# A change to a kernel

A Trainium2 kernel in raw Bass. Each change is traced through the code before it is run; then its result is given, and at the end why.

## The inputs

From the reference program:

~~~python
kernel_name = 'mk_xattn_ffn_d2_seqx_r4_64b215'
~~~

The reference program's inputs, by name, type and shape:

~~~text
x: float32 [4, 512, 512]
ctx_2048: float32 [4, 512, 512]
mask_1xSxS2_ff0: float32 [1, 512, 512]
L0_xattn_w: float32 [512]
L0_xattn_u: float32 [512]
L0_ffn_centroids: float32 [16, 512]
L0_ffn_gate_bias: float32 [16]
L0_ffn_wg_s: float32 [512, 512]
L0_ffn_wu_s: float32 [512, 512]
L0_ffn_wd_s: float32 [512, 512]
L0_ffn_wg: float32 [16, 512, 256]
L0_ffn_wu: float32 [16, 512, 256]
L0_ffn_wd: float32 [16, 256, 512]
L1_xattn_Wq: float32 [512, 2048]
L1_xattn_bq: float32 [2048]
L1_xattn_Wk: float32 [512, 512]
L1_xattn_bk: float32 [512]
L1_xattn_Wv: float32 [512, 512]
L1_xattn_bv: float32 [512]
L1_xattn_Wo: float32 [2048, 512]
L1_xattn_qn_w: float32 [128]
L1_xattn_kn_w: float32 [128]
L1_ffn_w_fc: float32 [2048, 512]
L1_ffn_w_proj: float32 [512, 2048]
~~~

## The kernel

This version passes the check below. Parts that the changes do not touch are left out, as marked.

~~~python
from contextlib import ExitStack
import concourse.bass as bass
from concourse import mybir
F32 = mybir.dt.float32
BF16 = mybir.dt.bfloat16
I32 = mybir.dt.int32
U32 = mybir.dt.uint32
ALU = mybir.AluOpType
ACT = mybir.ActivationFunctionType
AX = mybir.AxisListType
P = 128
B, S, C = 4, 512, 512
TOK = B * S
NT = TOK // P
TPB = S // P
KC = C // P
LN_EPS = 1e-5
E_ROUTED = 16
F_EXP = 256
FC = F_EXP // P
SHARED_RATIO = 0.1
NH, NKV, HD = 16, 4, 128
GROUP = NH // NKV
RMS_EPS = 1e-6
# ... lines 25 to 30 stand in the diff
    def mark(self, ins):
        ins.then_inc(self.sem, 1)
        self.n += 1
    def wait(self):
        self.eng.wait_ge(self.sem, self.base + self.n)
class Names:
    def __init__(self, nc, stack, stage):
        self.nc, self.stack, self.stage, self.sems = nc, stack, stage, []
        stack.callback(self.clear)
    def clear(self):
        self.nc.clear_and_free_semaphores(self.sems)
        self.nc.all_engine_barrier()
    def sb(self, name, shape, dt):
        return self.stack.enter_context(self.nc.sbuf_tensor(f"{self.stage}_{name}", shape, dt))
    def ps(self, name, shape, dt):
        return self.stack.enter_context(self.nc.psum_tensor(f"{self.stage}_{name}", shape, dt))
    def sem(self, name):
        self.sems.append(self.nc.alloc_semaphore(f"{self.stage}_{name}"))
        return self.sems[-1]
def stage_setup(nc, ident, ident_bf, time_row):
    made = nc.alloc_semaphore("setup_made")
    with nc.Block() as block:
        @block.gpsimd
        def _(pool):
            pool.memset(ident[:, :], 0.0).then_inc(made, 1)
            pool.memset(ident_bf[:, :], 0.0).then_inc(made, 1)
            pool.wait_ge(made, 2)
            for m in (ident, ident_bf):
                pool.affine_select(out=m[:, :], in_=m[:, :], compare_op=ALU.not_equal, fill=1.0, base=0,
                                   pattern=[[-1, P]], channel_multiplier=1).then_inc(made, 1)
            pool.iota(time_row[:, :], [[1, S]], base=0, channel_multiplier=0,
                      allow_small_or_imprecise_dtypes=True).then_inc(made, 1)
            pool.wait_ge(made, 5)
def ln_stats(dve, sem, root_ready, X, stats, mv, rstd, start=0):
# ... lines 65 to 70 left out
    dve.tensor_scalar(rstd[:, :], mv[:, :, 1], LN_EPS, None, ALU.add).then_inc(sem, 1)
    dve.wait_ge(root_ready, 1)
    dve.reciprocal(rstd[:, :], rstd[:, :]).then_inc(sem, 1)
    dve.wait_ge(sem, start + 2 * NT + 2)
def ln_root(act, sem, root_ready, rstd, start=0):
    act.wait_ge(sem, start + 2 * NT + 1)
    act.activation(rstd[:, :], rstd[:, :], ACT.Sqrt).then_inc(root_ready, 1)
def stage_wkv(nc, X, ctxT, ident, time_row, x, ctx_t, wu_cols, w_row):
    ctxT_hi, ctxT_lo = ctxT
    with ExitStack() as stack:
        m = Names(nc, stack, "wkv")
        cols = m.sb("cols", [P, 2, KC], F32)
        cw, cu = cols[:, 0, :], cols[:, 1, :]
        wrow = m.sb("wrow", [1, C], F32)
        nwrow = m.sb("nwrow", [1, C], F32)
        wpos = m.sb("wpos", [P, KC], F32)
        upos = m.sb("upos", [P, KC], F32)
        wneg = m.sb("wneg", [P, KC], F32)
        bias_state = m.sb("bias_state", [P, KC], F32)
        bias_now = m.sb("bias_now", [P, KC], F32)
        decay = m.sb("decay", [P, KC], F32)
        stats = m.sb("stats", [P, NT, 6], F32)
# ... lines 93 to 99 stand in the diff
        f_now = [m.sb(f"f_now{j}", [P, S], F32) for j in range(2)]
        s_scan = [m.sb(f"s_scan{j}", [P, S + 1], F32) for j in range(2)]
        q_scan = [m.sb(f"q_scan{j}", [P, S + 1], F32) for j in range(2)]
        num = [m.sb(f"num{j}", [P, S], F32) for j in range(2)]
        den = [m.sb(f"den{j}", [P, S], F32) for j in range(2)]
        y = [m.sb(f"y{j}", [P, S], F32) for j in range(2)]
        pk = [m.ps(f"pk{j}", [P, S], F32) for j in range(2)]
# ... lines 107 to 113 stand in the diff
        root_ready = m.sem("root_ready")
        xn_ready = m.sem("xn_ready")
        k_ready = m.sem("k_ready")
        g_ready = m.sem("g_ready")
        hi_ready = m.sem("hi_ready")
        fst_ready = m.sem("fst_ready")
        fnow_ready = m.sem("fnow_ready")
        scan_done = m.sem("scan_done")
        nd_done = m.sem("nd_done")
        rec_done = m.sem("rec_done")
        v_free = m.sem("v_free")
# ... lines 125 to 130 stand in the diff
                sp.dma_start(cols[:, :, :], wu_cols).then_inc(par_loaded, 16)
                sp.dma_start(wrow[:, :], w_row).then_inc(par_loaded, 16)
                for b in range(B):
                    sp.dma_start(X[:, b * TPB:(b + 1) * TPB, :],
# ... lines 135 to 145 stand in the diff
                dve.tensor_scalar(wneg[:, :], cw, 0.0, None, ALU.min).then_inc(par, 1)
                dve.tensor_scalar(nwrow[:, :], wrow[:, :], 0.0, -1.0, ALU.max, ALU.mult).then_inc(par, 1)
                dve.wait_ge(par, 4)
                dve.tensor_tensor(bias_now[:, :], cu, upos[:, :], ALU.subtract).then_inc(par, 1)
                dve.tensor_tensor(bias_state[:, :], wpos[:, :], upos[:, :], ALU.add).then_inc(par, 1)
                dve.wait_ge(par, 6)
                dve.tensor_scalar(bias_state[:, :], bias_state[:, :], -1.0, None, ALU.mult).then_inc(par, 1)
                for j in range(2):
                    dve.memset(s_scan[j][:, 0:1], 0.0).then_inc(par, 1)
                    dve.memset(q_scan[j][:, 0:1], 0.0).then_inc(par, 1)
# ... lines 156 to 238 stand in the diff
    mv = m.sb("mv", [P, NT, 2], F32)
    rstd = m.sb("rstd", [P, NT], F32)
    xn = [m.sb(f"xn{j}", [P, C], F32) for j in range(2)]
    xf = [m.sb(f"xf{j}", [P, KC, P], F32) for j in range(2)]
    pt = [m.ps(f"pt{j}", [P, KC, P], F32) for j in range(2)]
    pl = [m.ps(f"pl{j}", [P, E_ROUTED], F32) for j in range(2)] if router else None
    stat = m.sem("stat")
    root_ready = m.sem("root_ready")
    xn_ready = m.sem("xn_ready")
    pt_ready = m.sem("pt_ready")
    xf_ready = m.sem("xf_ready")
    lo_ready = m.sem("lo_ready")
    logit_ready = m.sem("logit_ready")
    aff_ready = m.sem("aff_ready")
    row_hi = m.sem("row_hi")
    row_lo = m.sem("row_lo")
    def vector(dve):
        ln_stats(dve, stat, root_ready, X, stats, mv, rstd)
        with dve.Fori(0, NT // 2) as i:
            for j in range(2):
# ... lines 259 to 262 left out
                dve.tensor_scalar(xn[j][:, :], X[:, t, :], mv[:, t, 0:1], rstd[:, bass.ds(t, 1)],
                                  ALU.subtract, ALU.mult).then_inc(xn_ready, 1)
    def tensor(pe):
# ... lines 266 to 268 left out
        with pe.Fori(0, NT // 2) as i:
            for j in range(2):
                t = 2 * i + j
                pe.wait_ge(xn_ready, t + 1)
                pe.wait_ge(xf_ready, t + 1)
                for k in range(KC):
                    ins = pe.transpose(pt[j][:, k, :], xn[j][:, k * P:(k + 1) * P], ident[:, :])
# ... lines 276 to 283 left out
    def scalar(act):
# ... lines 285 to 290 left out
        with act.Fori(0, NT // 2) as i:
            for j in range(2):
                t = 2 * i + j
                if router:
                    act.wait_ge(xn_ready, t + 1)
                    act.activation(router[2][:, t, 0:C], xn[j][:, :], ACT.Copy).then_inc(row_hi, 1)
# ... lines 297 to 300 left out
                act.activation(xnT_hi[:, :, bass.ds(t * P, P)], pt[j][:, :, :], ACT.Copy)
                act.activation(xf[j][:, :, :], pt[j][:, :, :], ACT.Copy).then_inc(xf_ready, 1)
# ... lines 303 to 305 left out
    def gpsimd(pool):
# ... lines 307 to 309 left out
        with pool.Fori(0, NT // 2) as i:
            for j in range(2):
                t = 2 * i + j
                if router:
                    pool.wait_ge(row_hi, t + 1)
                    pool.tensor_tensor(router[2][:, t, C:], xn[j][:, :], router[2][:, t, 0:C],
                                       ALU.subtract).then_inc(row_lo, 1)
                pool.wait_ge(xf_ready, t + 1 + LEAD)
                pool.tensor_tensor(xnT_lo[:, :, bass.ds(t * P, P)], xf[j][:, :, :],
                                   xnT_hi[:, :, bass.ds(t * P, P)], ALU.subtract).then_inc(lo_ready, 1)
    return vector, tensor, scalar, gpsimd, aff_ready
SLOTS = 256
SUB = SLOTS // P
# ... lines 323 to 325 left out
def stage_route(nc, X, xnT, rows, share, slot, w_rows, ident, centroids, gate_bias):
    with ExitStack() as stack:
# ... lines 328 to 330 left out
        bias = m.sb("bias", [P, E_ROUTED], F32)
# ... lines 332 to 339 left out
        earlier = m.sb("earlier", [P, P], BF16)
# ... lines 341 to 345 left out
        before = m.sb("before", [P, NT + 1, E_ROUTED], F32)
# ... lines 347 to 360 left out
        step = m.sem("step")
        both_ready = m.sem("both_ready")
        count_ready = m.sem("count_ready")
        vector, tensor, scalar, gpsimd, aff_ready = ln_transpose(m, X, xnT, ident, (cent, aff, rows))
        with nc.Block() as block:
            @block.sync
            def _(sp):
                sp.dma_start(cent[:, :, :], centroids).then_inc(loaded, 16)
                sp.dma_start(bias[:, :], gate_bias).then_inc(loaded, 16)
                sp.wait_ge(loaded, 32)
            @block.tensor
            def _(pe):
# ... lines 373 to 378 left out
                pe.matmul(p_rank[:, :], earlier[:, :], both[:, :], start=True, stop=True).then_inc(count_ready, 1)
# ... lines 380 to 383 left out
            def _(pool):
# ... lines 385 to 391 left out
                pool.memset(earlier[:, :], 1.0).then_inc(made, 1)
                pool.wait_ge(made, 5)
                pool.affine_select(out=earlier[:, :], in_=earlier[:, :], compare_op=ALU.is_gt, fill=0.0, base=0,
# ... lines 395 to 397 left out
            def _(dve):
                dve.memset(before[:, 0, :], 0.0).then_inc(step, 1)
                dve.memset(one_row[:, :], 1.0).then_inc(step, 1)
                vector(dve)
                done = Steps(dve, step)
# ... lines 403 to 406 left out
                done.mark(dve.tensor_tensor(biased[:, :, :], aff[:, :, :],
                                            bias[:, :].unsqueeze(1).to_broadcast(wide), ALU.add))
# ... lines 409 to 417 left out
                for k in range(2):
                    done.mark(dve.tensor_tensor(hot[k][:, :, :], expert_no[:, :, :],
                                                top_f[:, :, k:k + 1].to_broadcast(wide), ALU.is_equal))
                done.wait()
                dve.tensor_tensor(both[:, :], hot[0][:, :, :].rearrange("p t e -> p (t e)"),
                                  hot[1][:, :, :].rearrange("p t e -> p (t e)"), ALU.add).then_inc(both_ready, 1)
                for k in range(2):
                    done.mark(dve.tensor_tensor(picked[k][:, :, :], aff[:, :, :], hot[k][:, :, :], ALU.mult))
                done.wait()
                for k in range(2):
                    done.mark(dve.tensor_reduce(share[k][:, :], picked[k][:, :, :], AX.X, ALU.add))
                done.wait()
                done.mark(dve.tensor_tensor(total[:, :], share[0][:, :], share[1][:, :], ALU.add))
                done.wait()
                done.mark(dve.tensor_scalar(total[:, :], total[:, :], 1e-9, None, ALU.add))
                done.wait()
                done.mark(dve.reciprocal(total[:, :], total[:, :]))
                done.wait()
                for k in range(2):
                    done.mark(dve.tensor_tensor(share[k][:, :], share[k][:, :], total[:, :], ALU.mult))
                dve.wait_ge(count_ready, 2)
                for t in range(NT):
                    done.wait()
                    done.mark(dve.tensor_tensor(before[:, t + 1, :], before[:, t, :], p_count[:, t, :], ALU.add))
                done.wait()
                done.mark(dve.tensor_scalar(filled[:, :], before[:, NT, :], SLOTS - 1.0, None, ALU.add))
# ... lines 444 to 451 left out
                done.mark(dve.tensor_tensor_scan(tiles_end[:, :], one_row[:, :], tiles[:, :], 0.0, ALU.mult, ALU.add))
                done.wait()
                done.mark(dve.tensor_tensor(base[:, :], tiles_end[:, :], tiles[:, :], ALU.subtract))
                done.wait()
                done.mark(dve.tensor_scalar(base[:, :], base[:, :], float(SLOTS), None, ALU.mult))
                done.mark(dve.tensor_tensor(place[:, :, :], p_rank[:, :].rearrange("p (t e) -> p t e", e=E_ROUTED),
                                            before[:, 0:NT, :], ALU.add))
                done.wait()
                done.mark(dve.tensor_tensor(place[:, :, :], place[:, :, :],
                                            base[:, :].unsqueeze(1).to_broadcast(wide), ALU.add))
                done.wait()
                for k in range(2):
                    done.mark(dve.tensor_tensor(picked[k][:, :, :], place[:, :, :], hot[k][:, :, :], ALU.mult))
                done.wait()
                for k in range(2):
                    done.mark(dve.tensor_reduce(slot_f[k][:, :], picked[k][:, :, :], AX.X, ALU.add))
# ... lines 468 to 470 left out
                done.mark(dve.tensor_tensor(passed[:, :, :], tile_no[:, :, :], tiles_end[:, :].unsqueeze(1)
                                            .to_broadcast([P, TILES_R, E_ROUTED]), ALU.is_ge))
                done.wait()
                done.mark(dve.tensor_reduce(owner[:, :], passed[:, :, :], AX.X, ALU.add))
                done.wait()
                done.mark(dve.tensor_scalar(owner[:, :], owner[:, :], E_ROUTED - 1.0, float(P), ALU.min, ALU.mult))
                done.wait()
                done.mark(dve.tensor_tensor(owner[:, :], owner[:, :], row_no[:, :], ALU.add))
# ... lines 479 to 489 left out
def stage_shared(nc, X, xnT, rows, slot, slot_rows, w_gate_up, w_down):
# ... lines 491 to 493 left out
    with ExitStack() as stack:
# ... lines 495 to 505 left out
        py = [m.ps(f"py{i}", [P, C], F32) for i in range(4)]
# ... lines 507 to 512 left out
        g_ready = m.sem("g_ready")
        hid_ready = m.sem("hid_ready")
        hi_ready = m.sem("hi_ready")
        lo_ready = m.sem("lo_ready")
        y_ready = m.sem("y_ready")
        y_added = m.sem("y_added")
        scattered = m.sem("scattered")
        with nc.Block() as block:
# ... lines 521 to 527 left out
            def _(pool):
                pool.sem_inc(w_ready, 1)
                with pool.Fori(0, n_exp // 2) as e2:
                    for j in range(2):
                        e = 2 * e2 + j
                        pool.wait_ge(w_loaded, 32 * e + 32)
                        pool.wait_ge(y_ready, 4 * NG * (e + 1))
# ... lines 535 to 538 left out
                        pool.tensor_tensor(gu[j][1][:, :, :], gu_f[:, :, :], gu[j][0][:, :, :],
                                           ALU.subtract).then_inc(w_ready, 1)
                        pool.tensor_tensor(dn[j][1][:, :, :], dn_f[:, :, :], dn[j][0][:, :, :],
                                           ALU.subtract).then_inc(w_ready, 1)
# ... lines 543 to 548 left out
            def _(pe):
                pe.sem_inc(y_ready, Y_LEAD)
                with pe.Fori(0, n_exp // 2) as e2:
                    for j in range(2):
                        with pe.Fori(0, NG) as g:
                            n = (2 * e2 + j) * NG + g
                            pe.wait_ge(w_ready, 2 * (2 * e2 + j) + 3)
                            for f in range(FC):
                                for which, bank, ready in ((0, pg, pg_ready), (1, pu, pu_ready)):
                                    pe.wait_ge((g_ready, hid_ready)[which], FC * n + f + 1)
# ... lines 559 to 565 left out
                                    ins.then_inc(ready, 1)
                            for f in range(FC):
                                pe.wait_ge(lo_ready, FC * n + f + 1)
                                for i in range(4):
# ... lines 570 to 575 left out
                                    if f == FC - 1:
                                        ins.then_inc(y_ready, 1)
            @block.scalar
            def _(act):
                act.preload_act_table(ACT.Silu)
                act.sem_inc(g_ready, LEAD)
                with act.Fori(0, n_exp * NG) as n:
                    for f in range(FC):
                        act.wait_ge(pg_ready, FC * n + f + 1)
                        act.wait_ge(hid_ready, FC * n + f + 1)
                        act.activation(act_g[f][:, :], pg[f][:, :], ACT.Silu).then_inc(g_ready, 1)
                        act.wait_ge(hid_ready, FC * n + f + 1 + LEAD)
                        act.wait_ge(y_ready, 4 * n + Y_LEAD)
                        act.activation(hid_hi[f][:, :], hid[f][:, :], ACT.Copy).then_inc(hi_ready, 1)
            @block.vector
            def _(dve):
                dve.sem_inc(hid_ready, LEAD)
                dve.sem_inc(y_added, 4)
                with dve.Fori(0, n_exp) as e:
                    with dve.Fori(0, NG) as g:
                        n = e * NG + g
                        for f in range(FC):
                            dve.wait_ge(g_ready, FC * n + f + 1 + LEAD)
                            dve.wait_ge(pu_ready, FC * n + f + 1)
                            dve.tensor_tensor(hid[f][:, :], act_g[f][:, :], pu[f][:, :], ALU.mult).then_inc(hid_ready, 1)
                            dve.wait_ge(hi_ready, FC * n + f + 1)
                            dve.tensor_tensor(hid_lo[f][:, :], hid[f][:, :], hid_hi[f][:, :],
                                              ALU.subtract).then_inc(lo_ready, 1)
                        for i in range(4):
                            dve.wait_ge(y_ready, 4 * n + i + 1 + Y_LEAD)
                            xt = X[:, 4 * g + i, :]
                            dve.scalar_tensor_tensor(xt, py[i][:, :], SHARED_RATIO, xt,
                                                     ALU.mult, ALU.add).then_inc(y_added, 1)
def stage_routed(nc, slot_rows, slot_out, w_rows, w_table):
    assert TILES_R % 2 == 1
    with ExitStack() as stack:
# ... lines 612 to 625 left out
        py = [m.ps(f"py{s}", [P, C], F32) for s in range(SUB)]
        ident_bf = m.sb("ident", [P, P], BF16)
# ... lines 628 to 642 left out
        g_ready = m.sem("g_ready")
        hid_ready = m.sem("hid_ready")
        hi_ready = m.sem("hi_ready")
        lo_ready = m.sem("lo_ready")
        y_ready = m.sem("y_ready")
# ... lines 648 to 658 left out
        with nc.Block() as block:
# ... lines 660 to 680 left out
            def _(pe):
                pe.sem_inc(t_ready, LEAD)
                pe.sem_inc(pu_ready, 2 * FC)
                pe.sem_inc(y_ready, 2 * SUB)
                pe.wait_ge(made, 2)
                def transposes(i, j):
                    pe.wait_ge(x_loaded[j], 16 * ((i - j) // 2 + 1) if isinstance(i, int) else 8 * (i - j) + 16)
# ... lines 688 to 695 left out
                def gate_up(i, j, f):
# ... lines 697 to 700 left out
                    for which, bank, ready, free in ((0, pg, pg_ready, g_ready), (1, pu, pu_ready, hid_ready)):
# ... lines 702 to 707 left out
                        ins.then_inc(ready, 1)
                def down(i, j):
                    pe.wait_ge(dn_lo, i + 1)
                    for f in range(FC):
                        pe.wait_ge(lo_ready, FC * i + f + 1 + FC)
                        for s in range(SUB):
# ... lines 714 to 720 left out
                            if f == FC - 1:
                                ins.then_inc(y_ready, 1)
# ... lines 723 to 737 left out
            def _(act):
                act.preload_act_table(ACT.Silu)
                act.sem_inc(xt_hi, LEAD)
                act.sem_inc(g_ready, FC)
                def weights(i, j, part):
# ... lines 743 to 745 left out
                    if part == 2:
                        act.wait_ge(y_ready, SUB * i + SUB)
# ... lines 748 to 751 left out
                def x_high(i, j):
                    act.wait_ge(t_ready, i + 1 + LEAD)
                    act.wait_ge(pu_ready, FC * i + FC)
                    act.activation(xT[j][0][:, :, :], pt[0][:, :, :], ACT.Copy).then_inc(xt_hi, 1)
                def silu(i, f):
                    act.wait_ge(pg_ready, FC * i + f + 1)
                    act.wait_ge(hid_ready, FC * i + f + 1)
                    act.activation(act_g[f][:, :], pg[f][:, 0:SLOTS], ACT.Silu).then_inc(g_ready, 1)
                def hidden_high(i, j, f):
                    act.wait_ge(hid_ready, FC * i + f + 1 + FC)
                    act.wait_ge(y_ready, SUB * i + SUB)
                    act.activation(hid_p[j][f][0][:, :], hid[f][:, :], ACT.Copy).then_inc(hi_ready, 1)
# ... lines 764 to 790 left out
            def _(dve):
# ... lines 792 to 801 left out
                def hidden(i, f):
                    dve.wait_ge(g_ready, FC * i + f + 1 + FC)
                    dve.wait_ge(pu_ready, FC * i + f + 1 + 2 * FC)
                    dve.wait_ge(lo_ready, FC * i + f + 1)
                    dve.tensor_tensor(hid[f][:, :], act_g[f][:, :], pu[f][:, 0:SLOTS], ALU.mult).then_inc(hid_ready, 1)
                def hidden_low(i, j, f):
                    dve.wait_ge(hi_ready, FC * i + f + 1)
                    dve.tensor_tensor(hid_p[j][f][1][:, :], hid[f][:, :], hid_p[j][f][0][:, :],
                                      ALU.subtract).then_inc(lo_ready, 1)
                def down_low(i, j):
                    dve.wait_ge(dn_hi, i + 1)
                    dve.tensor_tensor(w[j][1][:, GU:], w_f[j][:, GU:], w[j][0][:, GU:], ALU.subtract).then_inc(dn_lo, 1)
                def copy_out(i, j):
                    for s in range(SUB):
                        dve.wait_ge(y_ready, SUB * i + s + 1 + 2 * SUB)
                        if s == 0:
                            dve.wait_ge(stored[j], 8 * (i - j) + 16)
                        dve.tensor_copy(y[j][:, s, :], py[s][:, :]).then_inc(y_copied, 1)
# ... lines 820 to 844 left out
            def _(pool):
# ... lines 846 to 849 left out
                def fetch(i, j):
                    pool.tensor_copy(row[j][:, :], w_rows[:, bass.ds(i, 1)]).then_inc(row_ready, 1)
# ... lines 852 to 856 left out
                def low(i, j):
                    pool.wait_ge(gu_hi, i + 1)
                    pool.tensor_tensor(w[j][1][:, 0:GU], w_f[j][:, 0:GU], w[j][0][:, 0:GU],
                                       ALU.subtract).then_inc(gu_lo, 1)
# ... lines 861 to 871 left out
def stage_combine(nc, X, share, slot, slot_out):
    DEPTH = 4
    with ExitStack() as stack:
# ... lines 875 to 877 left out
        x_added = m.sem("x_added")
        with nc.Block() as block:
            @block.gpsimd
            def _(pool):
                for t in range(NT):
                    if t >= DEPTH:
                        pool.wait_ge(x_added, 2 * (t - DEPTH + 1))
# ... lines 885 to 889 left out
            def _(dve):
                for t in range(NT):
                    dve.wait_ge(fetched[t % DEPTH], 32 * (t // DEPTH + 1))
                    for k in range(2):
                        if k:
                            dve.wait_ge(x_added, 2 * t + 1)
                        dve.scalar_tensor_tensor(X[:, t, :], y[t % DEPTH][k][:, :], share[k][:, t:t + 1], X[:, t, :],
                                                 ALU.mult, ALU.add).then_inc(x_added, 1)
def stage_kv(nc, ctxT, KT, v_parts, ident, w_kv, bias_kv, kn_w, slot_rows):
    Z_TILES = 4
    KW = NKV * HD
    with ExitStack() as stack:
# ... lines 902 to 904 left out
        bias = m.sb("bias", [P, 2, KW], F32)
# ... lines 906 to 915 left out
        pk = [m.ps(f"pk{j}", [P, KW], F32) for j in range(2)]
# ... lines 917 to 929 left out
        step = m.sem("step")
# ... lines 931 to 940 left out
        with nc.Block() as block:
            @block.sync
            def _(sp):
                for i in range(2):
                    sp.dma_start(w_f[:, i, :, :], w_kv[i]).then_inc(w_loaded, 16)
                sp.dma_start(bias[:, :, :], bias_kv).then_inc(c_loaded, 16)
# ... lines 947 to 963 left out
            def _(pe):
# ... lines 965 to 967 left out
                def project(t, j):
                    for which, bank, ready, free in ((0, pk, pk_ready, kf_ready), (1, pv, pv_ready, vf_ready)):
# ... lines 970 to 975 left out
                        ins.then_inc(ready, 1)
# ... lines 977 to 988 left out
            def _(act):
                act.preload_act_table(ACT.Sqrt)
                act.wait_ge(w_loaded, 32)
                act.activation(w[0][:, :, :, :], w_f[:, :, :, :], ACT.Copy).then_inc(w_hi, 1)
                def squares(t, j):
# ... lines 994 to 996 left out
                    act.activation(V[0][:, :, t, :], vf[j][:, :].rearrange("p (g d) -> p g d", d=HD),
                                   ACT.Copy).then_inc(vhi_ready, 1)
                    act.wait_ge(msq_ready, t + 1)
                    act.activation(root[:, :], msq[:, :], ACT.Sqrt).then_inc(root_ready, 1)
                def high(t, j):
                    act.wait_ge(pt_ready, t + 1 + LEAD)
                    act.activation(KT[0][:, :, bass.ds(t * P, P)], pt[j][:, :, :], ACT.Copy).then_inc(khi_ready, 1)
# ... lines 1004 to 1009 left out
            def _(dve):
# ... lines 1011 to 1017 left out
                def normalise(t, j):
                    done = Steps(dve, step, STEPS * t)
                    dve.wait_ge(pk_ready, t + 1)
                    dve.tensor_tensor(kf[j][:, :], pk[j][:, :], bias[:, 0, :], ALU.add).then_inc(kf_ready, 1)
                    dve.wait_ge(pv_ready, t + 1)
                    dve.wait_ge(vlo_ready, t + 1)
                    dve.tensor_tensor(vf[j][:, :], pv[j][:, :], bias[:, 1, :], ALU.add).then_inc(vf_ready, 1)
                    dve.wait_ge(sq_ready, t + 1)
                    done.mark(dve.tensor_reduce(ssq[:, :], ksq[:, :].rearrange("p (g d) -> p g d", d=HD),
                                                AX.X, ALU.add))
                    done.wait()
                    dve.tensor_scalar(msq[:, :], ssq[:, :], 1.0 / HD, RMS_EPS, ALU.mult, ALU.add).then_inc(msq_ready, 1)
                    dve.wait_ge(root_ready, t + 1)
                    done.mark(dve.reciprocal(rk[:, :], root[:, :]))
                    done.wait()
                    dve.wait_ge(pt_ready, t + 1)
                    for h in range(NKV):
                        s = slice(h * HD, (h + 1) * HD)
                        ins = dve.scalar_tensor_tensor(kn[j][:, s], kf[j][:, s], rk[:, h:h + 1], kw[:, :],
                                                       ALU.mult, ALU.mult)
                        if h == NKV - 1:
                            ins.then_inc(kn_ready, 1)
                    assert done.n == STEPS
# ... lines 1041 to 1059 left out
def stage_attention(nc, X, xnT, KT, v_parts, ident_bf, mask, w_q, w_o, bq_cols, qn_w):
# ... lines 1061 to 1066 left out
    with ExitStack() as stack:
# ... lines 1068 to 1101 left out
        v_loaded = m.sem("v_loaded")
# ... lines 1103 to 1131 left out
        y_ready = m.sem("y_ready")
        x_added = m.sem("x_added")
# ... lines 1134 to 1149 left out
        with nc.Block() as block:
# ... lines 1151 to 1164 left out
            def _(pe):
# ... lines 1166 to 1213 left out
                def times_v(it, N):
                    h, i = N // TPB, N % TPB
                    half = (TILES // 2) * it + N // 2
                    pe.wait_ge((t_even, t_odd)[N % 2], half + 2)
                    if N == 0:
                        pe.wait_ge(v_loaded, 32 * it + 48)
                    if i == 0:
                        pe.wait_ge(o_lo, GROUP * it + h + 1)
                    for a, c in ((0, 0), (0, 1), (1, 0)):
                        ins = pe.matmul(bank_o[:, :], V[a][:, it % 2 * TPB + i, :], pT[N % 2][:, c, :],
                                        start=(i == 0 and a + c == 0), stop=(i == TPB - 1 and a == 1))
                    ins.then_inc(pv_step, 1)
# ... lines 1226 to 1238 left out
                def turns(it, cur, prev, nxt):
                    for N in range(TILES):
                        if cur:
                            scores(it, N)
                        for it_h, h in heads(it, N, 5, cur, nxt):
                            sum_squares(it_h, h)
                        tile = lagging(it, N, T_LAG, cur, prev)
                        if tile:
                            transposes(*tile)
                        tile = lagging(it, N, V_LAG, cur, prev)
                        if tile and tile[1] % TPB:
                            times_v(*tile)
                        for half in range(2):
                            for it_h, h in heads(it, N, half, cur, nxt):
                                project(it_h, h, half)
                        if prev and N >= TILES // 2:
                            output(it - 1, (N - TILES // 2) // 2, N % 2)
                        if tile and tile[1] % TPB == 0:
                            times_v(*tile)
# ... lines 1258 to 1265 left out
            def _(act):
# ... lines 1267 to 1273 left out
                def evacuate(it, h):
# ... lines 1275 to 1278 left out
                    act.activation(qf[h][:, :], bank_q[:, :], ACT.Identity,
                                   bias=bq[:, bass.ds(it // B * GROUP + h, 1)]).then_inc(qf_ready, 1)
# ... lines 1281 to 1313 left out
                def turns(it, cur, prev, nxt):
                    for N in range(TILES):
                        tile = lagging(it, N, V_LAG + 1, cur, prev)
                        if tile and tile[1] % TPB == TPB - 1:
                            value_high(tile[0], tile[1] // TPB)
                        tile = lagging(it, N, T_LAG + 1, cur, prev)
                        if tile and tile[1] % 2:
                            copy_odd(*tile)
                        for it_h, h in heads(it, N, 2, cur, nxt):
                            evacuate(it_h, h)
                        if cur:
                            exponent(it, N)
                        tile = lagging(it, N, 1, cur, prev)
                        if tile:
                            prob_high(*tile)
                        for it_h, h in heads(it, N, 6, cur, nxt):
                            root(it_h, h)
                        for it_h, h in heads(it, N, 8, cur, nxt):
                            query_high(it_h, h)
# ... lines 1333 to 1341 left out
            def _(dve):
# ... lines 1343 to 1354 left out
                def normalise(it, h):
                    dve.wait_ge(rq_ready, GROUP * it + h + 1)
                    dve.scalar_tensor_tensor(qf[h][:, :], qf[h][:, :], nqw[:, 0:1], rq[:, :],
                                             ALU.mult, ALU.mult).then_inc(qn_ready, 1)
# ... lines 1359 to 1385 left out
                def turns(it, cur, prev, nxt):
                    for N in range(TILES):
                        if prev and N > TILES // 2 and N % 2 == 0:
                            add_output(it - 1, (N - TILES // 2) // 2 - 1)
                        tile = lagging(it, N, T_LAG + 1, cur, prev)
                        if tile and tile[1] % 2 == 0:
                            copy_even(*tile)
                        tile = lagging(it, N, V_LAG + 1, cur, prev)
                        if tile and tile[1] % TPB == TPB - 1:
                            value_low(tile[0], tile[1] // TPB)
                        if cur:
                            mask_max(it, N)
                        tile = lagging(it, N, 1, cur, prev)
                        if tile:
                            invert(*tile)
                        tile = lagging(it, N, 2, cur, prev)
                        if tile:
                            prob_low(*tile)
                        for it_h, h in heads(it, N, 7, cur, nxt):
                            normalise(it_h, h)
                        if prev and N == TILES - 1:
                            add_output(it - 1, TPB - 1)
# ... lines 1408 to 1495 left out
class Rounding:
# ... lines 1497 to 1515 left out
    def add(self, pool, n, j):
        pool.wait_ge(self.m_ready, n + 1)
        pool.tensor_tensor(self.v[j][:, :], self.v[j][:, :], self.m[j][:, :], ALU.add).then_inc(self.t_ready, 1)
    def subtract(self, dve, n, j, out):
        dve.wait_ge(self.t_ready, n + 1)
        dve.tensor_tensor(out, self.v[j][:, :], self.m[j][:, :], ALU.subtract).then_inc(self.o_ready, 1)
def stage_quantise(nc, X, xqT, w8_fc, w8_proj_dram, scales, ident_bf, w_fc, w_proj):
    WIDTH = 1024
    NP = KC * FF // WIDTH
    with ExitStack() as stack:
# ... lines 1526 to 1528 left out
        xn = m.sb("xn", [P, NT * C], F32)
# ... lines 1530 to 1541 left out
        xn_ready = m.sem("xn_ready")
        top_ready = m.sem("top_ready")
        all_ready = m.sem("all_ready")
        step = m.sem("step")
# ... lines 1546 to 1677 left out
def stage_down(nc, X, R, r_top, w8_proj_dram, scales, out):
# ... lines 1679 to 1681 left out
    with ExitStack() as stack:
# ... lines 1683 to 1693 left out
        step = m.sem("step")
# ... lines 1695 to 1761 left out
def build(nc, x, ctx_t, wu_cols, w_row, centroids, gate_bias, w_gate_up, w_down, w_table,
          w_kv, bias_kv, kn_w, w_q, w_o, bq_cols, qn_w, mask, w_fc, w_proj, out):
    with ExitStack() as keep:
        def tensor(stack, name, shape, dt, **where):
            return stack.enter_context(nc.sbuf_tensor(name, shape, dt, **where))
        X = tensor(keep, "X", [P, NT, C], F32)
        ident = tensor(keep, "ident", [P, P], F32)
# ... lines 1769 to 1772 left out
        with ExitStack() as attention:
            KT = [tensor(attention, f"KT_{h}", [P, NKV, TOK], BF16) for h in ("hi", "lo")]
            with ExitStack() as first:
                ctxT = [tensor(first, f"ctxT_{h}", [P, KC, TOK], BF16) for h in ("hi", "lo")]
                with ExitStack() as wkv:
                    time_row = tensor(wkv, "time_row", [1, S], F32)
# ... lines 1779 to 1849 left out
~~~

## The check

Each version is built for the chip and then run in the instruction-level simulator with its race detector on. The run must end, and the outputs must be finite and agree with the reference within bounds. A version can fail by a data race, a semaphore race, a deadlock, NaN or inf, wrong values, a read of memory that it has not written, or a refusal by the build. The simulator fills memory that was never written with NaN and refuses most reads of bytes that still belong to an earlier tile.

## Change 1, to the kernel above

~~~diff
--- before.py
+++ after.py
@@ -25,6 +25,7 @@
 FF = 2048
 FFC = FF // P
 FP8_MAX = 448.0
+LEAD = 2
 class Steps:
     def __init__(self, eng, sem, base=0):
         self.eng, self.sem, self.base, self.n = eng, sem, base, 0
@@ -93,7 +94,7 @@
         mv = m.sb("mv", [P, NT, 2], F32)
         rstd = m.sb("rstd", [P, NT], F32)
         xn = [m.sb(f"xn{j}", [P, TPB, P], F32) for j in range(2)]
-        v = [m.sb(f"v{j}", [P, S], F32) for j in range(2)]
+        v = [m.sb(f"v{c}", [P, S], F32) for c in range(KC)]
         g_state = [m.sb(f"g_state{j}", [P, S], F32) for j in range(2)]
         g_now = [m.sb(f"g_now{j}", [P, S], F32) for j in range(2)]
         f_state = [m.sb(f"f_state{j}", [P, S], F32) for j in range(2)]
@@ -107,7 +108,7 @@
         py = [m.ps(f"py{j}", [P, TPB, P], F32) for j in range(2)]
         x_loaded = [m.sem(f"x_loaded{b}") for b in range(B)]
         par_loaded = m.sem("par_loaded")
-        v_loaded = [m.sem(f"v_loaded{j}") for j in range(2)]
+        v_loaded = [m.sem(f"v_loaded{c}") for c in range(KC)]
         par = m.sem("par")
         decay_ready = m.sem("decay_ready")
         stat = m.sem("stat")
@@ -125,6 +126,18 @@
         y_ready = m.sem("y_ready")
         yt_ready = m.sem("yt_ready")
         x_added = m.sem("x_added")
+        def turns(eng, *steps):
+            def batch(b):
+                for c in range(KC):
+                    for step, lag in steps:
+                        earlier = c < lag
+                        if isinstance(b, int) and (b == 0 and earlier or b == B and not earlier):
+                            continue
+                        step(b + (c - lag) // KC, (c - lag) % KC)
+            batch(0)
+            with eng.Fori(1, B) as b:
+                batch(b)
+            batch(B)
         with nc.Block() as block:
             @block.sync
             def _(sp):
@@ -135,11 +148,12 @@
                                  x[b].rearrange("(t p) c -> p t c", p=P)).then_inc(x_loaded[b], 16)
                 with sp.Fori(0, B) as b:
                     for c in range(KC):
-                        j = c % 2
                         sp.wait_ge(v_free, 2 * (b * KC + c) + 2)
-                        sp.dma_start(v[j][:, :], ctx_t[b, c * P:(c + 1) * P, :]).then_inc(v_loaded[j], 16)
+                        sp.dma_start(v[c][:, :], ctx_t[b, c * P:(c + 1) * P, :]).then_inc(v_loaded[c], 16)
             @block.vector
             def _(dve):
+                dve.sem_inc(y_ready, LEAD)
+                dve.sem_inc(x_added, LEAD)
                 dve.wait_ge(par_loaded, 32)
                 dve.tensor_scalar(wpos[:, :], cw, 0.0, None, ALU.max).then_inc(par, 1)
                 dve.tensor_scalar(upos[:, :], cu, 0.0, None, ALU.max).then_inc(par, 1)
@@ -156,83 +170,93 @@
                 for b in range(B):
                     dve.wait_ge(x_loaded[b], 16)
                 ln_stats(dve, stat, root_ready, X, stats, mv, rstd)
-                def normalise(b, c, n):
+                def normalise(b, c):
+                    dve.wait_ge(k_ready, b * KC + c + 1)
                     for i in range(TPB):
                         t = b * TPB + i
                         ins = dve.tensor_scalar(xn[c % 2][:, i, :], X[:, t, c * P:(c + 1) * P], mv[:, t, 0:1],
                                                 rstd[:, t:t + 1] if isinstance(t, int) else rstd[:, bass.ds(t, 1)],
                                                 ALU.subtract, ALU.mult)
                     ins.then_inc(xn_ready, 1)
+                def scans(b, c):
+                    j, n = c % 2, b * KC + c
+                    dve.wait_ge(g_ready, n + 1 + LEAD)
+                    dve.wait_ge(fst_ready, n + 1)
+                    for scan, g in ((q_scan, g_state), (s_scan, f_state)):
+                        dve.tensor_tensor_scan(scan[j][:, 1:S + 1], decay[:, c:c + 1].to_broadcast([P, S]),
+                                               g[j][:, :], 0.0, ALU.mult, ALU.add).then_inc(scan_done, 1)
+                def divide(b, c):
+                    j, n = c % 2, b * KC + c
+                    dve.wait_ge(nd_done, 2 * n + 2 + 2 * LEAD)
+                    dve.wait_ge(yt_ready, n + 1)
+                    dve.tensor_copy(y[j][:, 0:1], v[c][:, 0:1]).then_inc(v_free, 1)
+                    dve.reciprocal(den[j][:, :], den[j][:, :]).then_inc(rec_done, 1)
+                    dve.wait_ge(rec_done, n + 1)
+                    dve.tensor_tensor(y[j][:, 1:S], num[j][:, 1:S], den[j][:, 1:S], ALU.mult).then_inc(y_ready, 1)
+                def add(b, c):
+                    dve.wait_ge(yt_ready, b * KC + c + 1 + LEAD)
+                    xs = X[:, bass.ds(b * TPB, TPB), c * P:(c + 1) * P]
+                    dve.tensor_tensor(xs, py[c % 2][:, :, :], xs, ALU.add).then_inc(x_added, 1)
                 dve.wait_ge(decay_ready, 1)
-                with dve.Fori(0, B) as b:
-                    for c in range(KC):
-                        j, n = c % 2, b * KC + c
-                        normalise(b, c, n)
-                        dve.wait_ge(g_ready, n + 1)
-                        dve.wait_ge(fst_ready, n + 1)
-                        dve.tensor_tensor_scan(q_scan[j][:, 1:S + 1], decay[:, c:c + 1].to_broadcast([P, S]),
-                                               g_state[j][:, :], 0.0, ALU.mult, ALU.add).then_inc(scan_done, 1)
-                        dve.tensor_tensor_scan(s_scan[j][:, 1:S + 1], decay[:, c:c + 1].to_broadcast([P, S]),
-                                               f_state[j][:, :], 0.0, ALU.mult, ALU.add).then_inc(scan_done, 1)
-                        dve.wait_ge(fnow_ready, n + 1)
-                        dve.wait_ge(scan_done, 2 * n + 2)
-                        dve.tensor_tensor(den[j][:, :], q_scan[j][:, 0:S], g_now[j][:, :], ALU.add).then_inc(nd_done, 1)
-                        dve.tensor_tensor(num[j][:, :], s_scan[j][:, 0:S], f_now[j][:, :], ALU.add).then_inc(nd_done, 1)
-                        dve.wait_ge(nd_done, 2 * n + 2)
-                        dve.tensor_copy(y[j][:, 0:1], v[j][:, 0:1]).then_inc(v_free, 1)
-                        dve.reciprocal(den[j][:, :], den[j][:, :]).then_inc(rec_done, 1)
-                        dve.wait_ge(rec_done, n + 1)
-                        dve.tensor_tensor(y[j][:, 1:S], num[j][:, 1:S], den[j][:, 1:S], ALU.mult).then_inc(y_ready, 1)
-                        dve.wait_ge(yt_ready, n + 1)
-                        xs = X[:, bass.ds(b * TPB, TPB), c * P:(c + 1) * P]
-                        dve.tensor_tensor(xs, py[j][:, :, :], xs, ALU.add).then_inc(x_added, 1)
+                turns(dve, (normalise, 0), (scans, 1), (divide, 2), (add, 3))
             @block.scalar
             def _(act):
-                act.sem_inc(v_free, 4)
+                act.sem_inc(v_free, 2 * KC)
+                act.sem_inc(g_ready, LEAD)
                 ln_root(act, stat, root_ready, rstd)
                 act.wait_ge(par, 11)
                 act.activation(decay[:, :], wneg[:, :], ACT.Exp).then_inc(decay_ready, 1)
-                with act.Fori(0, B) as b:
-                    for c in range(KC):
-                        j, n = c % 2, b * KC + c
-                        act.wait_ge(k_ready, n + 1)
-                        act.activation(g_state[j][:, :], pk[j][:, :], ACT.Exp, bias=bias_state[:, c:c + 1])
-                        act.activation(g_now[j][:, :], pk[j][:, :], ACT.Exp,
-                                       bias=bias_now[:, c:c + 1]).then_inc(g_ready, 1)
-                        act.wait_ge(v_loaded[j], (b * 2 + c // 2) * 16 + 16)
-                        act.activation(ctxT_hi[:, c, bass.ds(b * S, S)], v[j][:, :], ACT.Copy).then_inc(hi_ready, 1)
+                def exponentials(b, c):
+                    j, n = c % 2, b * KC + c
+                    act.wait_ge(k_ready, n + 1 + LEAD)
+                    act.wait_ge(nd_done, 2 * n + 2)
+                    act.activation(g_state[j][:, :], pk[j][:, :], ACT.Exp, bias=bias_state[:, c:c + 1])
+                    act.activation(g_now[j][:, :], pk[j][:, :], ACT.Exp, bias=bias_now[:, c:c + 1]).then_inc(g_ready, 1)
+                    act.wait_ge(v_loaded[c], b * 16 + 16)
+                    act.activation(ctxT_hi[:, c, bass.ds(b * S, S)], v[c][:, :], ACT.Copy).then_inc(hi_ready, 1)
+                turns(act, (exponentials, 0))
             @block.gpsimd
             def _(pool):
-                with pool.Fori(0, B) as b:
-                    for c in range(KC):
-                        j, n = c % 2, b * KC + c
-                        pool.wait_ge(v_loaded[j], (b * 2 + c // 2) * 16 + 16)
-                        pool.wait_ge(g_ready, n + 1)
-                        pool.tensor_tensor(f_state[j][:, :], g_state[j][:, :], v[j][:, :],
-                                           ALU.mult).then_inc(fst_ready, 1)
-                        pool.tensor_tensor(f_now[j][:, :], g_now[j][:, :], v[j][:, :],
-                                           ALU.mult).then_inc(fnow_ready, 1)
-                        pool.wait_ge(hi_ready, n + 1)
-                        pool.tensor_tensor(ctxT_lo[:, c, bass.ds(b * S, S)], v[j][:, :],
-                                           ctxT_hi[:, c, bass.ds(b * S, S)], ALU.subtract).then_inc(v_free, 1)
+                pool.sem_inc(nd_done, 2 * LEAD)
+                def times_v(b, c):
+                    j, n = c % 2, b * KC + c
+                    pool.wait_ge(v_loaded[c], b * 16 + 16)
+                    pool.wait_ge(g_ready, n + 1 + LEAD)
+                    for f, g, ready in ((f_state, g_state, fst_ready), (f_now, g_now, fnow_ready)):
+                        pool.tensor_tensor(f[j][:, :], g[j][:, :], v[c][:, :], ALU.mult).then_inc(ready, 1)
+                    pool.wait_ge(hi_ready, n + 1)
+                    pool.tensor_tensor(ctxT_lo[:, c, bass.ds(b * S, S)], v[c][:, :],
+                                       ctxT_hi[:, c, bass.ds(b * S, S)], ALU.subtract).then_inc(v_free, 1)
+                def sums(b, c):
+                    j, n = c % 2, b * KC + c
+                    pool.wait_ge(scan_done, 2 * n + 2)
+                    pool.wait_ge(fnow_ready, n + 1)
+                    pool.wait_ge(y_ready, n + 1)
+                    for out, scan, now in ((den, q_scan, g_now), (num, s_scan, f_now)):
+                        pool.tensor_tensor(out[j][:, :], scan[j][:, 0:S], now[j][:, :], ALU.add).then_inc(nd_done, 1)
+                turns(pool, (sums, 1), (times_v, 0))
             @block.tensor
             def _(pe):
+                pe.sem_inc(k_ready, LEAD)
+                pe.sem_inc(yt_ready, LEAD)
                 pe.wait_ge(par, 11)
-                with pe.Fori(0, B) as b:
-                    for c in range(KC):
-                        j, n = c % 2, b * KC + c
-                        pe.wait_ge(xn_ready, n + 1)
-                        pe.matmul(pk[j][:, :], nwrow[0:1, c * P:(c + 1) * P], time_row[0:1, :],
-                                  start=True, stop=False)
-                        for i in range(TPB):
-                            ins = pe.matmul(pk[j][:, i * P:(i + 1) * P], xn[j][:, i, :], ident[:, :],
-                                            start=False, stop=(i == TPB - 1))
-                        ins.then_inc(k_ready, 1)
-                        pe.wait_ge(y_ready, n + 1)
-                        for i in range(TPB):
-                            ins = pe.transpose(py[j][:, i, :], y[j][:, i * P:(i + 1) * P], ident[:, :])
-                        ins.then_inc(yt_ready, 1)
-LEAD = 2
+                def keys(b, c):
+                    j, n = c % 2, b * KC + c
+                    pe.wait_ge(xn_ready, n + 1)
+                    pe.wait_ge(g_ready, n + 1)
+                    pe.matmul(pk[j][:, :], nwrow[0:1, c * P:(c + 1) * P], time_row[0:1, :], start=True, stop=False)
+                    for i in range(TPB):
+                        ins = pe.matmul(pk[j][:, i * P:(i + 1) * P], xn[j][:, i, :], ident[:, :],
+                                        start=False, stop=(i == TPB - 1))
+                    ins.then_inc(k_ready, 1)
+                def transpose_back(b, c):
+                    j, n = c % 2, b * KC + c
+                    pe.wait_ge(y_ready, n + 1 + LEAD)
+                    pe.wait_ge(x_added, n + 1)
+                    for i in range(TPB):
+                        ins = pe.transpose(py[j][:, i, :], y[j][:, i * P:(i + 1) * P], ident[:, :])
+                    ins.then_inc(yt_ready, 1)
+                turns(pe, (keys, 0), (transpose_back, 2))
 def ln_transpose(m, X, xnT, ident, router=None):
     xnT_hi, xnT_lo = xnT
     stats = m.sb("stats", [P, NT, 6], F32)
~~~

### Trace

1. Hunks in order.
- `LEAD = 2` moves up to the top of the module.
- `v` goes from 2 to KC = 4 tiles of [P, S] F32.
- `v_loaded` goes from 2 to 4 semaphores.
- A helper `turns` is added; it emits steps with lags over batch 0, a loop 1..B-1, and a drain batch B.
- SP loads into `v[c]`, still after `v_free >= 2n+2`.
- DVE pre-increments `y_ready` and `x_added` by 2. Its loop splits into `normalise`, `scans`, `divide` and `add` with lags 0 to 3. The den/num additions leave it.
- ACT gives `v_free` 8 instead of 4 and `g_ready` 2, and gains a wait on `nd_done`.
- Pool pre-increments `nd_done` by 4 and runs `sums` (lag 1) before `times_v` (lag 0).
- PE pre-increments `k_ready` and `yt_ready` by 2 and runs `keys` (lag 0) and `transpose_back` (lag 2).
- The old `LEAD = 2` before `ln_transpose` goes.

2. `turns` indices. Take lag 3. In batch 0, c = 0..2 are skipped and c = 3 gives (0, 0). In the loop at b = 1, c = 0 gives (1 + (-3)//4, 1) = (0, 1). In batch B = 4, c = 0..2 give (3, 1), (3, 2), (3, 3), and c = 3 is skipped. Every step runs n = 0..15 once, in order. `normalise` covers both an int `t` and a register `t`. The name `LEAD` exists before all its uses.

3. `xn` and `pk`. Is `xn[j]` overwritten early? `normalise(n)` waits `k_ready >= n+1`. With base 2, n = 2 needs 3, which is `keys(0)`, the last reader of that slot. `keys(n)` waits `g_ready >= n+1`, so `keys(2)` needs `exponentials(0)`, the last reader of `pk[0]`. For n = 15 these name 13 and 13. Both slots are guarded.

4. `g_state`, `g_now`, `f_*` and the scans. `exponentials(n)` waits `nd_done >= 2n+2`; with base 4, n = 2 needs 6, both additions of `sums(0)`. Those waited `scan_done` 2 and `fnow_ready` 1, so `g_state[0]`, `g_now[0]` and `f_state[0]` have been read. `times_v(2)` and `scans(2)` wait `g_ready >= 5`, which comes from `exponentials(2)`, so they inherit that order for `f_now`, `f_state` and both scan tiles. The memset of scan column 0 reaches Pool through `par` 11, `decay_ready` and `scan_done`.

5. `den`, `num`, `y`, `py`. `sums(n)` waits `y_ready >= n+1`, hence `divide(n-2)`. `divide(n)` waits `nd_done >= 2n+6`, its own sums, and `yt_ready >= n+1`, hence `transpose_back(n-2)`. `transpose_back(n)` waits `y_ready >= n+3` and `x_added >= n+1`, hence `add(n-2)`. `add(n)` waits `yt_ready >= n+3`, its own transpose. Pool touches only SBUF here: `pool.tensor_tensor(out[j][:, :], scan[j][:, 0:S], now[j][:, :], ALU.add)` has no PSUM operand, so the moved additions are legal for it.

6. Deadlock. In slot s, DVE needs `keys(s-2)`, then `times_v(s-1)`, then `sums(s-2)`, then `transpose_back(s-3)`. Pool in slot s-1 runs `sums(s-2)`, needing `scans(s-2)` from DVE slot s-1 and `divide(s-4)`, and then `times_v(s-1)`. PE reaches `transpose_back(s-3)` in slot s-1, after `keys(s-1)`, whose `xn` was made in DVE slot s-1. Every need points to an earlier position, so no cycle appears. The first four loads pass on the initial 8.

7. `v_free`. This is the one semaphore of the pipeline with increments from two working engines: DVE's `dve.tensor_copy(y[j][:, 0:1], v[c][:, 0:1]).then_inc(v_free, 1)` in `divide`, and Pool's `ctxT_lo` subtraction in `times_v`. SP reuses `v[0]` at n = 4 after `v_free >= 10`, that is 8 + 2. Must those two be Pool(0) and DVE(0)?

In the earlier code, yes. Pool's item 1 needed `g_ready` 2, hence `k_ready` 2, hence `normalise(1)`, which DVE issued after `tensor_copy(0)` and after waiting `yt_ready` 1. So Pool(1) could not count before DVE(0).

Now `normalise(1)` is in DVE slot 1, while `divide(0)` is in slot 2 behind `normalise(2)` and `scans(1)`. Pool slot 1 runs `sums(0)`, then `times_v(1)`. The latter needs only `v_loaded[1]`, `g_ready >= 4` and `hi_ready >= 2`. Nothing in it waits for `divide(0)`. `sums(1)` in slot 2 waits `y_ready >= 2`, already met by the base, and so `times_v(2)` may also finish. Only `sums(2)`, with `y_ready >= 3`, needs `divide(0)`. So Pool may put in 3 increments while DVE has put in none: `v_free` = 11.

8. Consequence. The wait for 10 can be met by {Pool(0), DVE(0)} or by {Pool(0), Pool(1)}. In the second case SP starts the DMA into `v[0]` for n = 4 while `divide(0)` has still to read `v[0][:, 0:1]`; no other wait on SP orders them. The same holds at n = 5, where 12 should mean items 0 and 1 of both engines but Pool(0), Pool(1), Pool(2) and DVE(0) suffice, with `v[1]` unread by `divide(1)`. Widening `v` to four tiles does not help, because the threshold moved with it.

9. Which order occurs in time? After `fst_ready` 2, DVE does two 512-column scans and then reaches the copy of `divide(0)`, while Pool does the `f_now` product and the `ctxT_lo` subtraction. The Trainium skill's GPSIMD page puts a two-input op there at about 2.6 cycles per element at 1.2 GHz, so roughly 1.1 µs each, 2.2 µs for both. If a scan runs near one element per cycle, two take about 1.2 µs; the skill does not give a scan's rate. DVE(0) may then land before Pool(1) in an actual run. The bytes would be right on that schedule, yet the wait's meaning stays ambiguous, because Pool(1) and DVE(0) are unordered.

10. Other semaphores. `g_ready`, `k_ready`, `yt_ready`, `y_ready`, `x_added` and `nd_done` each have one engine that gives both base and work increments, so their counts name items exactly. `v_loaded[c]` has one load per batch, and the next load to that tile follows `v_free`. The added space is two tiles of 2 KiB per partition; the total cannot be formed.

11. Weighing. The pipeline's slots and counts hold except `v_free`, whose shared count lost the ordering that the serial DVE loop supplied. The ambiguity exists on every schedule; the overlapping access to `v[0]` is only possible, depending on timing. The forecast is a failure reported as a semaphore race on the wait for `v_free`, with a data race on `v` as the second candidate.

Verdict before the run: it fails with a semaphore race (chance of passing: 6 in 100).

### Result

The version failed with a semaphore race.

~~~text
SemaphoreRace: SP (I-9010) waits for semaphore $123 wkv_v_free >= 10, which can be met by Pool (I-670) (incremented it to 9), Pool (I-681) (incremented it to 10) and also by Pool (I-670) (incremented it to 9), DVE (I-229) (incremented it to 11): on hardware the wait may pass after either.
~~~

## Trying a fix

Steps 7 and 8 found this. SP's wait for 10 is the n = 4 load into `v[0]`; I-670 and I-681 are Pool's items 0 and 1, and I-229 is DVE's copy for item 0. Each engine needs its own count.

~~~diff
--- before.py
+++ after.py
@@ -124,4 +124,5 @@
         rec_done = m.sem("rec_done")
         v_free = m.sem("v_free")
+        v_copied = m.sem("v_copied")
         y_ready = m.sem("y_ready")
         yt_ready = m.sem("yt_ready")
@@ -149,5 +150,6 @@
                 with sp.Fori(0, B) as b:
                     for c in range(KC):
-                        sp.wait_ge(v_free, 2 * (b * KC + c) + 2)
+                        sp.wait_ge(v_free, b * KC + c + 1)
+                        sp.wait_ge(v_copied, b * KC + c + 1)
                         sp.dma_start(v[c][:, :], ctx_t[b, c * P:(c + 1) * P, :]).then_inc(v_loaded[c], 16)
             @block.vector
@@ -190,5 +192,5 @@
                     dve.wait_ge(nd_done, 2 * n + 2 + 2 * LEAD)
                     dve.wait_ge(yt_ready, n + 1)
-                    dve.tensor_copy(y[j][:, 0:1], v[c][:, 0:1]).then_inc(v_free, 1)
+                    dve.tensor_copy(y[j][:, 0:1], v[c][:, 0:1]).then_inc(v_copied, 1)
                     dve.reciprocal(den[j][:, :], den[j][:, :]).then_inc(rec_done, 1)
                     dve.wait_ge(rec_done, n + 1)
@@ -202,5 +204,6 @@
             @block.scalar
             def _(act):
-                act.sem_inc(v_free, 2 * KC)
+                act.sem_inc(v_free, KC)
+                act.sem_inc(v_copied, KC)
                 act.sem_inc(g_ready, LEAD)
                 ln_root(act, stat, root_ready, rstd)
~~~

With base 4 on each semaphore, both waits at n = 4 ask for 5: Pool's item 0 and DVE's item 0. ACT's base precedes any work increment, since the first loads wait for it. Each count then has one working engine in program order. The first four loads still pass. The patch adds one semaphore and no SBUF. The remaining risk is a second fault hidden by the first, although steps 3 to 6 hold on recount. Chance of passing: 88 in 100.

The patched version passed the check.

The run confirms that the patched version passes the check; it was not run on a chip. The patch cures the fault: SP's wait on each semaphore can now be met only by the base and one engine's releases in order. It gives up no lag, no tile and no part of the change beyond the shared count.

## Why change 1 failed

The deciding rule is the check's own, as its message states it: a wait must not be meetable by different sets of increments. DVE's copy for item 0 was ordered neither after SP's wait nor after Pool's item 1, the second of the two Pool increments that met it.

Before the change the serial DVE loop protected the shared count. Pool's item 1 needed `normalise` of item 1, which DVE issued after the copy of item 0.

A chip could be harmed: SP may refill `v[0]` before DVE reads its column 0, giving a wrong `y` (not run).

The trace in hindsight. The forecast of a semaphore race was right. Steps 7 and 8 decided it, and the count of 11 in step 7 recounts correctly.

Step 9 leaned the wrong way for the simulated run: it held that "DVE(0) may then land before Pool(1) in an actual run". The message has Pool reaching 10 and DVE only 11, so Pool(1) landed first there. That step rested on a guessed scan rate.

The result settles that the wait is reachable without DVE's copy. It does not show a DMA overlapping the read of `v[0]`. The patched version rules that overlap out, since SP's wait on `v_copied` orders the load after the copy.

To carry over. When a serial loop is split into lagged steps, recheck every semaphore that two engines increment: ask whether one engine can now run an item ahead and supply the count meant for the other.
